# A change to a kernel

A Trainium2 kernel in raw Bass. Each change is traced through the code before it is run; then its result is given, and at the end why.

## The inputs

The reference program's inputs, by name, type and shape:

~~~text
x: float32 [16, 128, 256]
ctx_512: float32 [16, 128, 128]
itok_BxS2xS_0_7: int32 [16, 128, 128]
L0_attn_W_Q: float32 [16, 256, 64]
L0_attn_b_Q: float32 [16, 64]
L0_attn_W_K: float32 [16, 256, 64]
L0_attn_b_K: float32 [16, 64]
L0_attn_W_V: float32 [16, 256, 64]
L0_attn_b_V: float32 [16, 64]
L0_attn_W_O: float32 [16, 64, 256]
L0_attn_b_O: float32 [256]
L0_xattn_proj_in: float32 [8, 512, 256]
L0_xattn_proj_out: float32 [8, 256, 512]
L0_ffn_router_w: float32 [256, 16]
L0_ffn_wg_r: float32 [16, 256, 64]
L0_ffn_wu_r: float32 [16, 256, 64]
L0_ffn_wd_r: float32 [16, 64, 256]
L0_ffn_wg_s: float32 [2, 256, 128]
L0_ffn_wu_s: float32 [2, 256, 128]
L0_ffn_wd_s: float32 [2, 128, 256]
L1_attn_Wqkv: float32 [256, 768]
L1_attn_Wproj: float32 [256, 256]
L1_attn_bproj: float32 [256]
L1_xattn_Wq: float32 [256, 256]
L1_xattn_bq: float32 [256]
L1_xattn_Wk: float32 [128, 256]
L1_xattn_bk: float32 [256]
L1_xattn_Wv: float32 [128, 256]
L1_xattn_bv: float32 [256]
L1_xattn_Wo: float32 [256, 256]
L1_xattn_bo: float32 [256]
L1_ffn_gate_w: float32 [8, 256]
L1_ffn_gate_b: float32 [8]
L1_ffn_rms_w: float32 [8]
L1_ffn_w1: float32 [8, 256, 512]
L1_ffn_b1: float32 [8, 512]
L1_ffn_w2: float32 [8, 512, 256]
L1_ffn_b2: float32 [8, 256]
~~~

## The kernel

This version passes the check below. Parts that the changes do not touch are left out, as marked.

~~~python
import math
import concourse.bass as bass
from concourse import mybir
DT = mybir.dt
F32, F32R, BF16, I32 = DT.float32, DT.float32r, DT.bfloat16, DT.int32
ACT = mybir.ActivationFunctionType
ALU = mybir.AluOpType
AX = mybir.AxisListType
P = 128
B, S, D = 16, 128, 256
DC = D // P
GB = 4
# ... lines 13 to 20 left out
FC = (SH_HID + R_N * R_MID) // P
# ... lines 22 to 29 left out
class Region:
    def __init__(self, nc, start, size):
        self.nc, self.start, self.at, self.end = nc, start, start, start + size
    def place(self, name, shape, dt):
# ... lines 34 to 37 left out
        t = self.nc.alloc_sbuf_tensor_at(name, shape, dt, offset=self.at)
        self.at += size
        assert self.at <= self.end, (name, self.at - self.start)
# ... lines 41 to 46 left out
    both = [w[:, i, :, :].rearrange("p t n -> p (t n)") for i in range(DC)]
# ... lines 48 to 57 left out
def program(nc, x_in, ctxT_in, itokT_in, w_a1, w_e1i, w_e1o, w_ffn, w_a4, w_a5, w_e6i, w_e6o,
# ... lines 59 to 93 left out
    ps = nc.alloc_psum_tensor("ps", [P, 8, GT], F32)
# ... lines 95 to 102 left out
    a5_at = r1c.at
# ... lines 104 to 109 left out
    n_km_at = n_end.at
# ... lines 111 to 153 left out
    def view(w, at, k, n):
        return [t[:, at:at + k * n].rearrange("p (k n) -> p k n", k=k) for t in w]
# ... lines 156 to 163 left out
    GW, WT, NGW, NP = 2, 2 * S, B // 2, 2 * B
# ... lines 165 to 167 left out
    def w_slot(G):
        W.QT[G] = m.place(f"wQT{G}", [P, 8, WT], F32)
        at = m.at
        W.KT[G] = m.place(f"wKT{G}", [P, 8, WT], F32)
        return at
# ... lines 173 to 176 left out
    m.at += 8 * KB
# ... lines 178 to 197 left out
        G, k = divmod(p, 4)
# ... lines 199 to 210 left out
    w_place = {f: F for F, f in enumerate(w_start() + [f for p in range(NP) for at in w_of_step(p) for f in at])}
    def w_fill(G, kind, j=0):
        return w_place[kind, (G, j)]
    def w_pairs(*at):
        return [(kind, i) for kind, i in at if 0 <= i < NP]
# ... lines 216 to 252 left out
    def w_tensor(pe, after):
# ... lines 254 to 258 left out
        def transposed_x(G):
            pe.wait_ge(x_loaded[G // 2], 16)
            bank = g_fill(w_fill(G, "x"))
            for ch in range(DC):
                for j in range(GW):
                    at = (ch * GW + j) * S
                    last = nc.tensor.transpose(bank[:, at:at + S], X[:, GW * G + j, ch * P:(ch + 1) * P], ident[:, :])
# ... lines 266 to 553 left out
    def mix_setup(tag, gelu, win, wout, first, pair0, per):
# ... lines 555 to 560 left out
        m.at = n_km_at if gelu else m2_hidden_at
# ... lines 562 to 572 left out
        else:
            c.slots = [pair(m, f"{tag}w{i}", [P, 2 * RAW]) for i in range(2)]
            c.slot0 = [Region(nc, r1.start + at * KB, 8 * KB).place(f"{tag}w{at}", [P, 2 * RAW], F32R) for at in (8, 40)]
        c.end, c.n = m.at, [0]
# ... lines 577 to 605 left out
    def cut(w, at, n):
        return [t[:, at:at + n] for t in w]
# ... lines 608 to 641 left out
    def mix_tensor_parts(pe, c):
        def transposed_x(k):
# ... lines 644 to 648 left out
            if c.gelu and k == 0:
                pe.wait_ge(N.s["g_evac"], n_filled(NGG - 1, NF - 1))
# ... lines 651 to 802 left out
    def gate_scale(v, c, at, part):
# ... lines 804 to 807 left out
        half = at // 2 if part == 2 and at >= 2 else at
        own = slice(at * GB, (at + 1) * GB) if part == 2 and at >= 2 else slice(at * 8, at * 8 + 8)
# ... lines 810 to 829 left out
        else:
            v.wait_ge(c.s["ex_ready"], at if at >= 2 else 1)
# ... lines 832 to 1008 left out
    assert m.at <= n_at
# ... lines 1010 to 1013 left out
        order = [("l", 0), ("e", 0)]
# ... lines 1015 to 1100 left out
    def ffn_tensor(pe, first_keys, first_queries):
# ... lines 1102 to 1105 left out
        def up(g, c):
            pe.wait_ge(s["sg_ready"], g * FC + c + 1)
            pe.wait_ge(s["t_done"], g * FC + c + 1)
            for part in range(2):
                at = (part * FC + c) * P
                for k in range(DC):
                    last = split3(nc, ps[:, 2 * part + c % 2, :], wgu[0][:, k, at:at + P], wgu[1][:, k, at:at + P],
# ... lines 1113 to 1216 left out
    def ffn_vector(v, link, of_mixture, following):
# ... lines 1218 to 1285 left out
        def steps(g, order):
            if type(g) is not int:
                link.begin(g, 1, F_LINKS)
            for kind, c in order:
# ... lines 1290 to 1294 left out
                    n_lo_qk(v, 0, kind[1], c)
                elif kind == "l":
                    logits(g)
                    if type(g) is int and g == 0:
                        of_mixture[0](0)
                elif kind == "a":
                    residual(g - 1)
                elif kind == "r":
                    router(g)
                elif kind == "t":
                    product(g, c)
                    if type(g) is int and g == 0 and 3 <= c < 6:
                        of_mixture[c - 2]()
                        if c == 5:
                            v.sem_inc(stage_done, 1)
                    if type(g) is int and g == 0 and 6 <= c < 10:
                        k = c - 6
                        n, at = (768, k * 768) if k < 2 else (256, 1536 + (k - 2) * 256)
                        split_unit(v, U_A4, k, cut(wA4, at, n), n, quarter=(D, k + 1) if k < 2 else None, whole=None if k < 2 else wo4[:, (k - 2) * D:(k - 1) * D])
                elif kind == "c":
                    gates_transposed(g)
                    if type(g) is int and g == 0:
                        of_mixture[0](1, 2, 3)
                elif kind == "h":
                    v.wait_ge(s["hi_ready"], g * FC + c + 1)
                    nc.vector.tensor_tensor(F3.hT[1][:, c % 3, :], F3.h32[:, c % 2, :], F3.hT[0][:, c % 3, :].bitcast(F32),
                                            ALU.subtract).then_inc(s["h_ready"], 1)
                elif kind == "m":
                    norm_stats(g - 1)
                elif kind == "n":
                    norm(g - 1)
            if type(g) is not int:
                link.end(NG - 1)
        ffn_groups(v, steps)
        def last_residual(j):
            if j == 0:
                v.wait_ge(s["d_full"], NG)
            residual_of(NG - 1, j)
            if j == GB - 1:
                v.wait_ge(s["r_done"], NG * GB + C1)
                v.sem_inc(stage_done, 1)
        return last_residual, lambda: norm_stats(NG - 1), lambda: norm(NG - 1)
    NGG = 2 * NG
    NQUADS, NSEQS = NGG * NQ, NGG * GB
    NF, NK, NQF, NV = DC + 2 * DC + GB, DC, 2 * DC, 3 * DC
    ROWS = 6 * HD
    LAID = 6 * 16
    N = Stage()
    m = r2.again()
    nQc_h = m.place("nQc_h", [P, DC, GT], F32R)
    N.XT = F3.XT
    m.at += 2 * DC * GT * 4
    N.Qc = nQc_h, m.place("nQc_l", [P, DC, GT], F32R)
    N.Kc = pair(m, "nKc", [P, DC, GT])
    N.CT = pair(m, "nCT", [P, GT])
    N.ctxg = m.place("nctxg", [P, GT], F32)
    m.at = r2.start + 32 * KB
    N.r = m.place("nr", [P, 2, D], F32)
    N.z = m.place("nz", [P, 2, D], F32)
    N.zT = m.place("nzT", [P, 2, DC, S], F32)
    N.rec = m.place("nrec", [P, H], F32)
    N.zr = m.place("nzr", [P, 4, S], F32)
    N.PT = m.place("nPT", [P, 2, QH, S], F32)
    N.XT0 = pair(Region(nc, m.at, 8 * KB), "nXT0", [P, DC, GT])
    N.Kc0 = pair(Region(nc, keep.start + B * D * 4, 8 * KB), "nKc0", [P, DC, GT])
    f_last = Region(nc, r1.start + 8 * FU * 4, 4 * KB).place("f3last", [P, GB, D], F32)
    N.Pr = m.place("nPr", [P, 4, QH, S], F32)
    assert m.at <= n_at
    N.V, N.Km, N.Qs, N.XB = n_V, n_Km, n_Qs, n_XB
    N.s = signals("n", "g_full g_evac xt_hi qk_hi ct_hi ct_ready ctx_loaded s_full s_max p_ready pt_full pt_even pt_odd z_full "
                       "z_zeroed zr_ready zb_full rec_done z_ready zt_full zt_ready eps_added o_full r_done xb_ready ln_var rstd_ready x_done")
    N.q_laid = [sem(f"n_q_laid{j}") for j in range(2)]
    N.k_laid = [sem(f"n_k_laid{j}") for j in range(2)]
    def pt_ready(n):
        return N.s["pt_odd" if n % 2 else "pt_even"], n // 2 + 1
    SB = (0, 1)
    TB, ZB5, EB = (2, 7), 3, 6
    ZROWS = 32
    def n_of(G):
        return (A4, A5)[G // NG]
# ... lines 1375 to 1386 stand in the diff
        return [(kind, (n - lag) // 4)] if (n - lag) % 4 == 0 and 0 <= (n - lag) // 4 < NSEQS else []
    N_STEPS = NQUADS + 17
# ... lines 1389 to 1396 stand in the diff
        for n in range(N_STEPS):
            later = n_following(n, 1)
            order += n_quad("t", n, 2) + (later if n == NQUADS - 1 else []) + n_quad("s", n)
            order += ([("me", 0)] if n == NQUADS - NQ + M_E_AT else []) + (later if n >= NQUADS else [])
            order += n_seq("ze", n, 5) + n_seq("zt", n, 8) + n_fill_of(n) + (later if n < NQUADS - 1 else [])
        return order
    def n_order_vector():
        order = list(n_fills(0).values())
        for n in range(N_STEPS):
            later = n_following(n - 1, 1)
            shared = [f for f in later if f[0] in ("mx", "ml")]
            back = n_seq("zn", n, 8) + n_quad("t", n, 2)
            order += n_quad("s", n) + (shared + back if n == NQUADS else back + shared)
            order += [("mv", 0)] if n == NQUADS - NQ + M_BIAS_AT else []
            order += n_seq("nb", n, 16) + n_seq("ns", n, 14) + n_seq("na", n, 11)
            order += n_fill_of(n - 1) + [f for f in later if f not in shared] + ([("fs", 0)] if n == 3 else []) + ([("fn", 0)] if n == 6 else [])
        return order
    def n_order_pool():
        order = []
        for n in range(N_STEPS):
            order += n_quad("s", n) + n_seq("na", n, 11) + n_seq("ns", n, 14)
            order += [("mg", 0)] if n == NQUADS - NQ + M_G_AT[0] + 1 else []
        return order
    M_X_AT, M_L_AT, M_U_AT, M_D_AT = (2, 4, 7, 9, 15, 16), (6, 11, 17), (16, 17, 18, 19), (20, 21)
    M_B_AT, M_G_AT, M_E_AT, M_BIAS_AT = (13,), (13, 15, 17), 17, 2
    def n_following(n, later=0):
        k = n - (NQUADS - NQ)
        order = [("m" + kind, at.index(k)) for kind, at in (("b", M_B_AT), ("x", M_X_AT), ("l", M_L_AT), ("d", M_D_AT), ("g", M_G_AT)) if k in at]
        blocks = [("mu", M_U_AT.index(k - later))] if k - later in M_U_AT else []
        return blocks + order if k == NQ else order + blocks
    n_ring = [f for f in n_order() if f[0] in ("x", "k", "q", "v") or f[0] == "zb" and f[1] < NSEQS - GB - 1]
    n_place = {f: F for F, f in enumerate(n_ring)}
    def n_bank(f):
        if f[0] == "q" and f[1][0] == 0:
            return ps[:, (FC % 2) + 2 * f[1][1], :]
        return ps[:, G0 + (n_place[f] % 2 if f in n_place else 0), :]
    def n_taken(f):
        kind, i = f
        if kind == "zb":
            return N.s["z_ready"], i + 1
        return N.s["g_evac"], n_filled(i[0], {"x": 0, "k": NK, "q": NQF, "v": NV}[kind] + i[1])
    def n_x(G):
        return N.XT0 if G == 0 else N.XT
    def n_keys(G):
        return N.Kc0 if G == 0 else N.Kc
    def n_lay_queries(queue, j, *only):
        for x in only or range(2):
            for t in range(3):
                own = slice(HD * (3 * x + t), HD * (3 * x + t + 1))
                seqs, tok = slice(2 * j, 2 * j + 2), slice(2 * j * S, (2 * j + 2) * S)
                queue.dma_start(N.Qs[own, :, seqs, :].rearrange("e p b s -> e p (b s)").bitcast(F32),
                                N.Qc[t % 2][:, x, tok].bitcast(F32)).then_inc(N.q_laid[j], 16)
    def n_sync(sp, beside):
        s = N.s
        def lay(to, j, own, c, x, done):
            seqs, tok = slice(2 * j, 2 * j + 2), slice(2 * j * S, (2 * j + 2) * S)
            sp.dma_start(to[own, :, seqs, :].rearrange("e p b s -> e p (b s)").bitcast(F32),
                         c[:, x, tok].bitcast(F32)).then_inc(done[j], 16)
        def lay_keys(G, j, *only):
            for x in only or range(2):
                for t in range(3):
                    own = slice(HD * (3 * x + t), HD * (3 * x + t + 1))
                    lay(N.Km[:, :, x, :, :], j, own, n_keys(G)[t // 2], x, N.k_laid)
        def lay_queries(j, *only):
            n_lay_queries(sp, j, *only)
        for G in range(NGG):
            if G == 0:
                for x in range(2):
                    sp.wait_ge(s["g_evac"], n_filled(G, NK + x))
                    sp.sem_inc(waited_sp, 1)
                    lay_keys(0, 0, x)
                sp.wait_ge(s["g_evac"], n_filled(G, NQF))
                sp.sem_inc(waited_sp, 1)
                lay_queries(0, 0)
                lay_keys(0, 1)
                sp.wait_ge(s["g_evac"], n_filled(G, NQF + 1))
                sp.sem_inc(waited_sp, 1)
                lay_queries(1)
            else:
                sp.wait_ge(s["g_evac"], n_filled(G, NK + 1))
# ... lines 1477 to 1487 left out
            if G >= NG - 1 and G + 2 < NGG:
# ... lines 1489 to 1491 left out
    def n_pool(pool, beside):
# ... lines 1493 to 1515 left out
        for kind, i in n_order_pool():
# ... lines 1517 to 1529 left out
            elif kind == "s" and i % NQ == 0:
                G = i // NQ
                if NG - 1 <= G < NGG - 1:
# ... lines 1533 to 1561 left out
    def n_tensor(pe, after, projections):
# ... lines 1563 to 1625 left out
        def back_z(B):
            pe.wait_ge(s["zr_ready"], B + 1)
            if ("zb", B) in n_place:
                bank = g_fill("zb", B)
            else:
                pe.wait_ge(s["g_evac"], n_filled(NGG - 1, NF - 1))
                pe.wait_ge(s["z_ready"], B)
                bank = n_bank(("zb", B))
# ... lines 1634 to 1652 left out
        for kind, i in n_order():
# ... lines 1654 to 1671 left out
            elif kind == "pv":
                values(i)
            elif kind == "zb":
                back_z(i)
            elif kind == "zt":
# ... lines 1677 to 1702 left out
    def n_scalar(act, after):
# ... lines 1704 to 1712 left out
        for kind, i in n_order_scalar():
# ... lines 1714 to 1731 left out
            elif kind == "mx":
                if i == DC:
                    for j in range(2):
                        act.wait_ge(N.k_laid[j], NGG * LAID)
                        act.sem_inc(waited_act, 1)
                        act.wait_ge(N.q_laid[j], NGG * LAID)
# ... lines 1738 to 1747 left out
            elif kind == "zt":
# ... lines 1749 to 1769 left out
    def n_vector(v, link, of_ffn, c6, after):
# ... lines 1771 to 1781 left out
        def normalised(B):
            zz = n_bank(("zb", B)).rearrange("p (h e) -> p h e", h=H)
# ... lines 1784 to 1866 left out
    with block as block:
        @block.sync
        def _(sp):
# ... lines 1870 to 1895 left out
            for k in range(4):
                n, at = (768, k * 768) if k < 2 else (256, 1536 + (k - 2) * 256)
                load_unit(sp, U_A4, k, w_a4[:, at:at + n], n)
# ... lines 1899 to 2093 left out
~~~

## The check

Each version is built for the chip and then run in the instruction-level simulator with its race detector on. The run must end, and the outputs must be finite and agree with the reference within bounds. A version can fail by a data race, a semaphore race, a deadlock, NaN or inf, wrong values, a read of memory that it has not written, or a refusal by the build. The simulator fills memory that was never written with NaN and refuses most reads of bytes that still belong to an earlier tile. The race detector takes semaphore waits and drains, with what follows from them, as order. Queue order serves between TensorE's matmuls and transposes, except in the row-tile case below; on another engine it does not order a compute instruction's write after an earlier compute instruction's read, whatever the distance. It also counts as data races, when nothing orders them, two engines on one PSUM bank and 32-partition quadrant, reads included; two matmuls from different row tiles of one tiling mode into one bank and quadrant; and two Pool instructions in which different Q7 cores both read or both write the same 16 partitions, the cores being counted from each operand's start partition. A wait on an engine's compute instruction covers its earlier compute instructions. Most reads of SBUF or PSUM bytes last written under another tensor's name are refused, padding included.

## Change 1, to the kernel above

~~~diff
--- before.py
+++ after.py
@@ -1375,12 +1375,12 @@
     def n_filled(G, f):
         return G * NF + f + 1
     def n_fills(G):
-        at = {0: ("x", 0), 2: ("x", 1), 4: ("k", 0), 5: ("k", 1), 6: ("q", 0), 8: ("q", 1),
-              9: ("v", 0), 10: ("v", 1), 12: ("v", 2), 14: ("v", 3)}
+        at = {0: ("x", 0), 2: ("x", 1), 3: ("k", 0), 5: ("k", 1), 6: ("q", 0), 7: ("q", 1),
+              9: ("v", 0), 11: ("v", 1), 13: ("v", 2), 15: ("v", 3)}
         return {k: (kind, (G, j)) for k, (kind, j) in at.items()}
     def n_fill_of(n):
         G, k = divmod(n, NQ)
-        return [n_fills(G + 1)[k]] if G + 1 < NGG and k in n_fills(G + 1) else []
+        return [n_fills(G + 1)[k]] if 0 < G + 1 < NGG and k in n_fills(G + 1) else []
     def n_quad(kind, n, lag=0):
         return [(kind, n - lag)] if 0 <= n - lag < NQUADS else []
     def n_seq(kind, n, lag):
@@ -1389,8 +1389,9 @@
     def n_order():
         order = list(n_fills(0).values())
         for n in range(N_STEPS):
-            order += n_quad("s", n) + n_seq("zt", n, 9) + n_quad("t", n, 2) + n_quad("pv", n, 3)
-            order += n_seq("zb", n, 7) + n_seq("o", n, 10) + n_fill_of(n) + n_following(n)
+            order += n_quad("s", n)
+            order += n_quad("pv", n, 4) + n_quad("pv", n, 3) if n % 2 == 0 else []
+            order += n_quad("t", n, 2) + n_seq("zt", n, 9) + n_seq("o", n, 10) + n_seq("zb", n, 7) + n_fill_of(n) + n_following(n)
         return order
     def n_order_scalar():
         order = list(n_fills(0).values())
~~~

### Trace

1. The diff, in order.
- `n_fills`: k0 moves from step 4 to 3, q1 from 8 to 7, v1, v2, v3 from 10, 12, 14 to 11, 13, 15. Touches `n_ring`, `n_place`, banks `G0 + place % 2`, `g_full`, `g_evac`, and all three engine orders.
- `n_fill_of`: guard `0 < G + 1` added; touches n = -1.
- `n_order` (TensorE): `pv` is issued in pairs on even n. The order within a step becomes s, pv, t, zt, o, zb, fill. Touches `s_full`, `pt_*`, `z_full`, `zt_full`, `o_full`, banks `TB`, `ZB5`.

2. Constants. `NF = 2 + 4 + 4 = 10`, the number of fills, whose sequence is unchanged, so `n_filled` still agrees. `NSEQS = NGG * GB` with lag step 4 gives 4 quads a sequence, NQ = 16. `NG` = B/GB = 4 gives NGG = 8, NQUADS = 128, NSEQS = 32, N_STEPS = 145; the lines defining NQ and NG are left out.

3. The guard. `n_order_vector` calls `n_fill_of(n - 1)`. At n = 0, `divmod(-1, 16)` = (-1, 15). Key 15 now exists, so unguarded it would repeat ("v", (0, 3)). `0 < 0` is false and the list is empty. At n = 111, G = 6, k = 15 yields ("v", (7, 3)); from n = 112, `G + 1 < NGG` fails. Each fill appears once.

4. Precedence and coverage. The conditional covers the whole sum, so odd n adds nothing. n = 2: pv(-2), pv(-1), none. n = 4: pv0, pv1. n = 64: pv60, pv61. n = 130: pv126, pv127. All 128 are issued once, ascending. Odd i keeps step i+3; even i slips to i+4.

5. TensorE stream, old against new.
Old step n: s(n), zt, t(n-2), pv(n-3).
New: step 2: s2, t0. Step 3: s3, t1. Step 4: s4, pv0, pv1, t2. Step 5: s5, t3. Step 6: s6, pv2, pv3, t4.
`N.PT` has 2 slots, with `pt_ready(n)` by parity. Does the evacuation of t(i+2) overwrite slot i%2 before pv(i) reads it? Old: t(i+2) at step i+4, pv(i) at step i+3, so pv(i) precedes. New, even i: pv(i) at step i+4, ahead of t(i+2) in that step. Odd i: pv(i) at i+3, t(i+2) at i+4. pv(i) still precedes t(i+2), so an evacuation that waits on `pt_full` for t(i+2) covers it: a wait on an engine's compute instruction covers its earlier compute instructions.

6. Cycle between pv and t? pv(i) needs t(i) evacuated. Odd i: t(i) at step i+2, pv(i) at i+3. VectorE handles t(i) for even i at step i+2 behind s(i+2), zn((i+2-8)/4), all fed by earlier TensorE steps or zb. zb(B) at step 4B+7, zn(B) at 4B+8; t(4B+6) evacuation follows it and feeds pv(4B+6) at 4B+10. No loop forms.

7. Things that relied on the old position of pv(i). Old: pv(i) preceded s(i+4) and t(i+2). New, even i: s(i+4) now precedes pv(i). A consumer of s(i+4) writes `N.Pr` slot i%4, read by t(i), issued at step i+2, still earlier. Could s(i+4) or its consumers wait on pv(i)? ScalarE at step n runs t(n-2), s(n), then ze at n = 4B+5; s(4B+6) precedes nothing ze(B) needs, since pv(4B+2), pv(4B+3) at step 4B+6 come after s(4B+6).

8. The meaning of ze. At ScalarE step 4B+5, `ze(B)` evacuates bank `ZB5` after `z_full`. If it needs all four quads, pv(4B+3) sat at step 4B+6 already. TensorE at step 4B+6 issues s(4B+6) first in both versions; with `SB` of two banks it needs s(4B+4) consumed, done at ScalarE step 4B+4, before ze. Then pv(4B+2), pv(4B+3): the latter needs t(4B+3), handled at step 4B+5 ahead of ze. pv(4B+4) moves from 4B+7 to 4B+8, further from ze(B). The bodies are left out.

9. zt, o, zb. zt(B) at 4B+9 now follows t(4B+7); o(B) at 4B+10 follows the pvs and t(4B+8). zb steps are 3 mod 4, o steps 2 mod 4, so their swap changes nothing. t(4B+7) needs bank `TB[1]` freed by t(4B+5), evacuated at step 4B+7. ScalarE's zt(B) sits at the end of step 4B+8, after s(4B+8); TensorE reaches zt(B) through s(4B+9), needing s(4B+7) consumed, and t(4B+7), needing p(4B+7). Both come earlier on ScalarE.

10. Ring. zb falls at k = 3, 7, 11, 15, just before k0, q1, v1, v3. The ring reads x0, x1, zb, k0, k1, q, q, zb... with places recomputed by `n_place`. A place waits for the one two back. zb(k=3) waits on x0, taken by k = 1; k0 on x1, k = 3; k1 (k=5) on zb, zn at 4; v3 (k=15) on v2, k = 14; x0 on zb(15), zn at next k = 0; x1 on v3, VectorE next k = 0. Each taker stands at an earlier or equal step without depending forward.

11. Buffer reuse. V fills move later: v(j) overwrites after pv of sequence j. Last pv for j: steps 6, 10, 14, 18. v3 at step 15 would precede pv(15) at 18, yet old step 14 did too, so V must hold more slots than one group; shape left out. k0 one step earlier writes `N.Kc`, read by the lay DMAs of the previous group; q1 likewise `N.Qc`. Those waits are left out. v3 is needed at pv 12 of the next group, far later.

12. Weighing. No printed line yields a fault. The riskiest change is the delayed even pv against the `N.PT` overwrite, closed by pv being issued ahead of `n_quad("t", n, 2)`. A deadlock or race through omitted waits remains possible. A pass is expected.

Verdict before the run: it passes the check (chance of passing: 70 in 100).

### Result

The version passed the check.

## Why change 1 passed

A near version failed with a data race:

~~~text
PsumBankConflict: PSUM bank conflict (core 0): PE WRITE(ps) and the earlier DVE READ(ps) both use PSUM bank 5, partitions 0-31, and nothing orders them: the earlier instruction is DVE instruction #1118 and engine PE is only synchronized with DVE instructions through #1117.
Prior Instruction I-15355 : DVE TensorCopy wait:S[n_g_full]>=10 out=[dt.float32@nV_82_set+816:[[2176, 128], [17, 16], [1, 16]]] in=[dt.float32@ps_set+2560:[[4096, 128], [1, 256]]]  update:S[n_g_evac]++1
[cut]
~~~

From that version to this one:

~~~diff
--- before.py
+++ after.py
@@ -1381,5 +1381,5 @@
     def n_fill_of(n):
         G, k = divmod(n, NQ)
-        return [n_fills(G + 1)[k]] if G + 1 < NGG and k in n_fills(G + 1) else []
+        return [n_fills(G + 1)[k]] if 0 < G + 1 < NGG and k in n_fills(G + 1) else []
     def n_quad(kind, n, lag=0):
         return [(kind, n - lag)] if 0 <= n - lag < NQUADS else []
~~~

The weak place is `n_fill_of(n - 1)` in `n_order_vector`. At n = 0 it computes `divmod(-1, NQ)`, which is (-1, 15) for NQ = 16 (inferred, not printed). The old table had no key 15, which protected the earlier kernel. The change adds `15: ("v", 3)`, so only `0 < G + 1` keeps ("v", (0, 3)) from entering VectorE's order a second time.

The near version lacks that guard, and its message fits the repeat. The `TensorCopy` waits `n_g_full>=10`, and `n_filled(0, NV + 3)` = 9 + 1 = 10. It reads `ps_set+2560`, bank 5, and writes `nV`.

That fill is place 9 of `n_ring`. The next odd place, 11, is ("x", (1, 1)), likely the PE write. It likely waits on `n_taken` of place 9, `g_evac` at 10, which the first copy already meets, so nothing orders it after the repeat. The repeat also adds an extra `n_g_evac` increment, which would let later waits pass one fill early (not run).

The deciding rule comes from the message: two engines on one bank and quadrant need an order. The Trainium skill, "PSUM — Partial Sum Buffer", agrees: such overlap raises `PSUM_COLLISION` and corrupts data. The simulator pass settles nothing about the chip.

The trace in hindsight. The forecast was right. Step 3 decided it, though step 12 ranked the `N.PT` overwrite as riskiest.

Step 10 is false in "k0, k1, q, q, zb": `zb` at k = 7 precedes q1, giving k0, k1, q0, zb, q1. Its listed waits still hold.

Step 7's "s(4B+6) precedes nothing ze(B) needs" is unsupported: `n_order` issues s(4B+6) before pv(4B+2) and pv(4B+3), and `ze`'s body is left out.

Steps 2, 5, 7, 8, 9 and 11 rested on left-out lines or guesses. The `nV` pattern (row 2176 = 8 × 272, offset 816 = 3 × 272) supports step 11's guess of more slots than one group. Step 11's "V fills move later: v(j) overwrites after pv of sequence j" is loose: v0 stays at step 9, and v2 at step 13 also precedes its last pv, at step 14. The run settles the deadlock and race doubts in the simulator only.

To carry over. When an entry of a step table moves to the last index of its period, check every caller that passes `n - 1` or another lag: `divmod` of -1 lands on that index and can issue an evacuation twice, with an unordered PSUM read and an extra semaphore increment.
